# A change to a kernel

A Trainium2 kernel in Tile for eight cores. Each change is traced through the code before it is run; then its result is given, and at the end why.

## The inputs

From the reference program:

~~~python
kernel_name = 'mk_flamingo_gated_d1_seqx_r4_0bcec6'
~~~

The reference program's inputs, by name, type and shape, before any split over the cores:

~~~text
x: bfloat16 [2, 512, 1024]
ctx_4096: bfloat16 [2, 1024, 1024]
g_xattn: bfloat16 [1]
g_ffn: bfloat16 [1]
L0_xattn_x1_scale: bfloat16 [1]
L0_xattn_x1_zp: bfloat16 [1]
L0_xattn_x2_scale: bfloat16 [1]
L0_xattn_x2_zp: bfloat16 [1]
L0_ffn_W_base: bfloat16 [1024, 1024]
L0_ffn_b_base: bfloat16 [1024]
L0_ffn_W_gate: bfloat16 [8, 1024]
L0_ffn_W_thr: bfloat16 [1024]
L0_ffn_b_thr: bfloat16 [1]
L0_ffn_A_w: bfloat16 [8, 16, 1024]
L0_ffn_B_w: bfloat16 [8, 1024, 16]
~~~

## The kernel

This version passes the check below.

~~~python
from contextlib import ExitStack
import concourse.bass as bass
import concourse.tile as tile
from concourse import mybir
from concourse.masks import make_identity
from concourse.libnrt import (PhysicalAddress, logical_to_physical_core_id, get_dma_mask_from_physical)
F32 = mybir.dt.float32
BF = mybir.dt.bfloat16
U8 = mybir.dt.uint8
ALU = mybir.AluOpType
ACT = mybir.ActivationFunctionType
AX = mybir.AxisListType
ENG = mybir.EngineType
POOL = ENG.Pool
def input_shard_spec():
    return {
        "x": ("core_a", ("core_b", "hbm"), None),
        "ctx_4096": ("core_a", None, "hbm"),
        "L0_ffn_W_base": (("hbm", "core_b"), None),
        "L0_ffn_b_base": ("hbm",),
        "L0_ffn_B_w": (None, "hbm", None),
    }
def peers(arm):
    base = arm.logical - arm.logical % 8
    return arm.logical % 8, [PhysicalAddress.from_phys(logical_to_physical_core_id(base + r, arm.node_id_4))
                             for r in range(8)]
def kernel(tc, ins, outs):
    nc = tc.nc
    V, S, G, T = nc.vector, nc.scalar, nc.gpsimd, nc.tensor
    x, ctx = ins["x"], ins["ctx_4096"]
    W, b = ins["L0_ffn_W_base"], ins["L0_ffn_b_base"]
    Wg, Wt = ins["L0_ffn_W_gate"], ins["L0_ffn_W_thr"]
    A, B = ins["L0_ffn_A_w"], ins["L0_ffn_B_w"]
    out = outs[0]
    D = 1024
    with (
        tc.tile_pool(name="sb", bufs=1) as sb,
        tc.tile_pool(name="ps", bufs=2, space=bass.MemoryType.PSUM) as ps,
        tc.tile_pool(name="pa", bufs=1, space=bass.MemoryType.PSUM) as pa,
    ):
        manual = ExitStack()
        manual.enter_context(tc.manual_schedule(engines={ENG.PE, ENG.DVE, ENG.Activation, ENG.Pool, ENG.SP}))
        def sbt(shape, name, dt=BF):
            return sb.tile(shape, dt, name=name)
        xt = sbt([128, D], "xt")
        scal = sbt([128, 7], "scal")
        ctxt = sbt([128, 8, 512], "ctxt")
        def ld_scal(q, i):
            n = ["L0_xattn_x2_scale", "L0_xattn_x2_zp", "L0_xattn_x1_scale", "L0_xattn_x1_zp",
                 "g_xattn", "g_ffn", "L0_ffn_b_thr"][i]
            q.dma_start(out=scal[:, i:i + 1], in_=ins[n][:].unsqueeze(0).to_broadcast([128, 1]))
        def ld_ctx(k):
            nc.sync.dma_start(out=ctxt[:, 2 * k:2 * k + 2, :],
                              in_=ctx[0, k * 256:(k + 1) * 256, :].rearrange("(c p) d -> p c d", p=128))
        for h in range(2):
            nc.sync.dma_start(out=xt[:, h * 512:(h + 1) * 512], in_=x[0, :, h * 512:(h + 1) * 512])
        ld_ctx(0)
        ld_scal(nc.sync, 2)
        ld_scal(nc.sync, 3)
        for k in range(1, 4):
            ld_ctx(k)
        half = sbt([128, 1], "half", F32)
        V.memset(half[:], -0.5)
        dummy = sbt([128, 1], "dummy", F32)
        S.activation(out=dummy[:], in_=half[:], func=ACT.Tanh)
        apid = nc.scalar.partition_id()
        mine = [((apid // 2) % 2) * 256, 256 - ((apid // 2) % 2) * 256]
        At = sbt([128, D], "At")
        for h, off in enumerate([(apid % 2) * 512, 512 - (apid % 2) * 512]):
            nc.scalar.dma_start(out=At[:, h * 512:(h + 1) * 512],
                                in_=A[:, :, bass.ds(off, 512)].rearrange("e r d -> (e r) d"))
        pid = nc.sync.partition_id()
        quarters = [((pid // 2) % 2) * 256, 256 - ((pid // 2) % 2) * 256]
        offs = [(pid % 2) * 512, 512 - (pid % 2) * 512]
        Gt = sbt([9, D], "Gt")
        Wn = [sbt([128, 2, 512], f"Wn{h}") for h in range(2)]
        Bt = sbt([128, 8, 64], "Bt")
        row = sbt([128, 512], "row")
        def ld_w(h):
            nc.sync.dma_start(out=Wn[h][:], in_=W[:, bass.ds(offs[h], 512)].rearrange("(c p) d -> p c d", p=128))
        ld_w(0)
        for h in range(2):
            sl, src = slice(h * 512, (h + 1) * 512), bass.ds(offs[h], 512)
            nc.sync.dma_start(out=Gt[0:8, sl], in_=Wg[:, src])
            nc.sync.dma_start(out=Gt[8:9, sl], in_=Wt[src].unsqueeze(0))
        xo = [sbt([128, 512], f"xo{s}") for s in range(2)]
        q1T = [sbt([128, 8, 128], f"q1T{s}") for s in range(2)]
        x1 = [[sbt([128, 4, 128], f"x1_{s}{h}") for h in range(2)] for s in range(2)]
        ev = [[sbt([128, 8, 256], f"ev{s}{f}") for f in range(2)] for s in range(2)]
        WT = [[sbt([128, 4, 256], f"WT{f}{h}") for h in range(2)] for f in range(2)]
        shared = [*WT[1], row, xo[0], xo[1], q1T[1], x1[0][1], x1[1][1], *ev[0], *ev[1]]
        ones = sbt([128, 128], "ones")
        V.memset(ones[:], 1.0)
        zrow = sbt([128, 512], "zrow")
        V.memset(zrow[:], 0.0)
        floor = sbt([128, 9], "floor", F32)
        V.memset(floor[:], 0.0)
        V.memset(floor[:, 8:9], 1e-30)
        vv = [sbt([128, 18], f"vv{s}", F32) for s in range(2)]
        for v in vv:
            V.memset(v[:, 8:9], 0.0)
        AT = sbt([128, 8, 139], "AT")
        V.memset(AT[:, :, 137:138], 1.0 / D)
        V.memset(AT[:, :, 138:139], -1.0 / D)
        wsm = sbt([128, 130], "wsm")
        ms = [sbt([128, 128], f"ms{s}") for s in range(2)]
        msT = [sbt([128, 128], f"msT{s}") for s in range(2)]
        for t in (row, wsm, *ms, *msT):
            V.memset(t[:], 0.0)
        invD = sbt([128, 1], "invD")
        V.memset(invD[:], 1.0 / D)
        for i in (0, 1, 4):
            ld_scal(nc.gpsimd, i)
        ident = sbt([128, 128], "ident")
        make_identity(nc, ident[:])
        for i in (5, 6):
            ld_scal(nc.gpsimd, i)
        def bank(name):
            return pa.tile([128, 512], F32, name=name)
        def bank16(name, pool=pa):
            return pool.tile([128, 8, 128], BF, name=name)
        wb = bank("B1")
        def warm(n):
            for _ in range(n):
                T.matmul(wb[:], ones[:], zrow[:], start=True, stop=True)
        with tc.collective(replica_groups=[list(range(8))], shared_outs=[t[:] for t in shared], sems=17) as cc:
            sems = list(cc.sems)
            sx, sq, s10, s11, sw0, sw1, sws = sems[0:7]
            done, done_out = sems[7:9]
            arrivals = {(1, 0): [(sems[9], 0, 2, 16), (sems[10], 2, 4, 32), (sems[11], 4, 8, 32)], (1, 1): [(sems[12], 0, 8, 80)],
                        (0, 0): [(sems[13], 0, 2, 16), (sems[14], 2, 4, 32), (sems[15], 4, 8, 32)], (0, 1): [(sems[16], 0, 8, 80)]}
            def send(pp, me, dst, out_ap, in_ap, sem, local=None):
                cc.remote_dma(out_ap, in_ap, remote_sem=sem, pid=pp[dst].pnc, routing_id=pp[dst].rid,
                              local_sem=local or done,
                              dma_engine_mask=get_dma_mask_from_physical(pp[me].phys, pp[dst].phys))
            def swap(out_ap, in_ap, sem):
                for arm in tc.SwitchCoreId([POOL], n=512):
                    me, pp = peers(arm)
                    send(pp, me, me ^ 1, out_ap, in_ap, sem)
                cc.wait_inc(sem, 16, acquire=[out_ap])
            sc = sbt([128, 16], "sc", F32)
            u1 = sbt([128, D], "u1", U8)
            q1 = sbt([128, D], "q1")
            u2 = sbt([128, 8, 512], "u2", U8)
            q2 = sbt([128, 8, 512], "q2")
            st = sbt([128, 2, 6], "st", F32)
            mv = sbt([128, 8], "mv", F32)
            def p1(e, k, n=1):
                o, i = u2[:, k:k + n, :], ctxt[:, k:k + n, :]
                if e is S:
                    e.activation(out=o, in_=i, func=ACT.Identity, scale=sc[:, 7:8], bias=sc[:, 1:2])
                else:
                    e.tensor_scalar(out=o, in0=i, scalar1=sc[:, 7:8], scalar2=sc[:, 1:2], op0=ALU.mult, op1=ALU.add)
            def p2(e, k, n=1):
                o, i = q2[:, k:k + n, :], u2[:, k:k + n, :]
                if e is S:
                    e.activation(out=o, in_=i, func=ACT.Identity, bias=sc[:, 13:14])
                elif e is G:
                    e.tensor_scalar(out=o, in0=i, scalar1=1.0, scalar2=sc[:, 13:14], op0=ALU.mult, op1=ALU.add)
                else:
                    e.tensor_scalar(out=o, in0=i, scalar1=sc[:, 1:2], scalar2=None, op0=ALU.subtract)
            warm(15)
            for h in range(2):
                V.bn_stats(out=st[:, h, :], in_=xt[:, h * 512:(h + 1) * 512])
            V.bn_aggr(out=mv[:, 0:2], in_=st[:].rearrange("p a b -> p (a b)"))
            V.tensor_scalar_add(out=mv[:, 2:3], in0=mv[:, 1:2], scalar1=1e-5)
            G.tensor_tensor(out=mv[:, 3:4], in0=mv[:, 2:3], in1=half[:], op=ALU.pow)
            V.tensor_copy(out=sc[:, 0:2], in_=scal[:, 0:2])
            V.reciprocal(out=sc[:, 7:8], in_=sc[:, 0:1])
            V.tensor_copy(out=sc[:, 2:4], in_=scal[:, 2:4])
            V.tensor_scalar(out=sc[:, 13:14], in0=sc[:, 1:2], scalar1=-1.0, scalar2=None, op0=ALU.mult)
            V.reciprocal(out=sc[:, 4:5], in_=sc[:, 2:3])
            S.activation(out=sc[:, 9:10], in_=scal[:, 4:5], func=ACT.Tanh)
            p1(S, 0)
            p1(G, 1)
            p2(G, 1)
            V.tensor_tensor(out=mv[:, 4:5], in0=mv[:, 3:4], in1=sc[:, 4:5], op=ALU.mult)
            V.scalar_tensor_tensor(out=mv[:, 6:7], in0=mv[:, 0:1], scalar=mv[:, 4:5], in1=sc[:, 3:4],
                                   op0=ALU.mult, op1=ALU.subtract, reverse1=True)
            V.scalar_tensor_tensor(out=sc[:, 11:12], in0=sc[:, 2:3], scalar=sc[:, 0:1], in1=sc[:, 9:10],
                                   op0=ALU.mult, op1=ALU.mult)
            V.tensor_scalar(out=u1[:, 0:512], in0=xt[:, 0:512], scalar1=mv[:, 4:5], scalar2=mv[:, 6:7],
                            op0=ALU.mult, op1=ALU.add)
            S.activation(out=u1[:, 512:], in_=xt[:, 512:], func=ACT.Identity, scale=mv[:, 4:5], bias=mv[:, 6:7])
            p2(S, 0)
            for arm in tc.SwitchCoreId([POOL], n=512):
                me, pp = peers(arm)
                h = me % 2
                send(pp, me, me ^ 1, xo[1][:], xt[:, (1 - h) * 512:(2 - h) * 512], sx)
                send(pp, me, me, xo[0][:], xt[:, h * 512:(h + 1) * 512], sx)
            cc.wait_inc(sx, 32, acquire=[xo[0][:], xo[1][:]])
            p1(G, 2)
            p1(S, 4, 2)
            P = [[bank(f"{n}{i}") for i in range(2)] for n in "AB"]
            begun = {}
            def mm1(s, k, last=False):
                for m in range(4):
                    l = xo[s][:, m * 128:(m + 1) * 128] if k is None else q2[:, k, m * 128:(m + 1) * 128]
                    r = ident[:] if k is None else q1T[s][:, k, :]
                    T.matmul(P[s][m // 2][:, (m % 2) * 128:(m % 2 + 1) * 128], l, r, start=(s, m // 2) not in begun,
                             stop=last, skip_group_check=True)
                    begun[s, m // 2] = True
            def put_x1(s):
                own, sq_ = [t[:].rearrange("p a b -> p (a b)") for t in (x1[s][0], sqv[s][0])]
                V.tensor_copy(out=own[:, 0:256], in_=P[s][0][:, 0:256])
                S.activation(out=own[:, 256:], in_=P[s][1][:, 0:256], func=ACT.Copy)
                V.tensor_tensor(out=sq_[:, 0:256], in0=own[:, 0:256], in1=own[:, 0:256], op=ALU.mult)
                S.activation(out=sq_[:, 256:], in_=P[s][1][:, 0:256], func=ACT.Square)
            def tps(t, src, n):
                for j in range(8):
                    T.transpose(t[:, j, 0:n], src[:, j * 128:(j + 1) * 128], ident[0:n, 0:n])
            tq = []
            for h in range(2):
                sl = slice(h * 512, (h + 1) * 512)
                V.tensor_scalar(out=q1[:, sl], in0=u1[:, sl], scalar1=sc[:, 3:4], scalar2=sc[:, 11:12],
                                op0=ALU.subtract, op1=ALU.mult)
                t = bank16("tp", ps)
                tq.append(t)
                for j in range(4):
                    T.transpose(t[:, j, :], q1[:, (4 * h + j) * 128:(4 * h + j + 1) * 128], ident[:])
            tA = bank16("HG0")
            tps(tA, At, 128)
            for h in range(2):
                V.tensor_copy(out=q1T[0][:, 4 * h:4 * h + 4, :], in_=tq[h][:, 0:4, :])
            swap(q1T[1][:], q1T[0][:], sq)
            G.memset(Wn[1][0:1, 0, 0:1], 0.0)
            G.memset(Bt[0:1, 0, 0:1], 0.0)
            ld_w(1)
            for f in range(2):
                sl = bass.ds(quarters[f], 256)
                nc.sync.dma_start(out=Bt[64 * f:64 * f + 64], in_=B[:, sl, :].rearrange("e (p c) r -> p e (c r)", c=4))
                nc.sync.dma_start(out=row[1:2, f * 256:(f + 1) * 256], in_=b[sl].unsqueeze(0))
            p1(S, 6)
            p2(S, 6)
            p1(G, 3)
            p2(G, 3)
            p2(V, 2)
            p1(V, 7)
            p2(V, 4)
            p2(V, 5)
            p2(V, 7)
            S.activation(out=AT[:, :, 0:128], in_=tA[:], func=ACT.Copy)
            wsp = [sbt([128, 2], f"wsp{h}", F32) for h in range(2)]
            junk = sbt([128, 512], "junk")
            def share(out_ap, in_ap, sem):
                for arm in tc.SwitchCoreId([POOL], n=512):
                    me, pp = peers(arm)
                    send(pp, me, me ^ 2, out_ap, in_ap, sem)
                cc.wait_inc(sem, 16, acquire=[out_ap])
            def w_weights(h):
                w_transposes(h)
                share(WT[1][h][:], WT[0][h][:], [sw0, sw1][h])
            def w_transposes(h):
                t = ps.tile([128, 4, 2, 128], BF, name="tp")
                for kk in range(4):
                    for c in range(2):
                        T.transpose(t[:, kk, c, :], Wn[h][:, c, kk * 128:(kk + 1) * 128], ident[:])
                S.activation(out=WT[0][h][:].rearrange("p a b -> p (a b)"), in_=t[:].rearrange("p a b c -> p (a b c)"),
                             func=ACT.Copy)
            sqv = [[sbt([128, 4, 128], f"sqv{s}{h}") for h in range(2)] for s in range(2)]
            Bc = sbt([128, 4, 8, 16], "Bc")
            for k in (1, 0, 2, None):
                mm1(0, k)
            w_weights(0)
            for k in (4, 6, 5, 7):
                mm1(0, k)
            mm1(0, 3, last=True)
            tG = bank16("HG1")
            tps(tG, Gt, 9)
            put_x1(0)
            V.tensor_copy(out=AT[:, :, 128:136], in_=tG[:, :, 0:8])
            V.tensor_scalar(out=AT[:, :, 136:137], in0=tG[:, :, 8:9], scalar1=0.5, scalar2=None, op0=ALU.mult)
            swap(x1[1][1][:], x1[0][0][:], s11)
            ts1 = sbt([128, 4, 137], "ts1")
            ts2 = sbt([128, 2, 137], "ts2")
            G.tensor_tensor(out=ts1[:], in0=AT[:, 0:4, 0:137], in1=AT[:, 4:8, 0:137], op=ALU.add)
            G.tensor_tensor(out=ts2[:], in0=ts1[:, 0:2, :], in1=ts1[:, 2:4, :], op=ALU.add)
            for k in (None, 0, 1, 2, 3, 4, 5, 6):
                mm1(1, k)
            mm1(1, 7, last=True)
            S.activation(out=sc[:, 10:11], in_=scal[:, 5:6], func=ACT.Tanh)
            for c in range(2):
                S.activation(out=junk[:], in_=Wn[0][:, c, :], func=ACT.Copy, accum_out=wsp[0][:, c:c + 1])
            V.tensor_scalar(out=sc[:, 12:13], in0=scal[:, 6:7], scalar1=0.5, scalar2=None, op0=ALU.mult)
            V.reduce_sum(out=wsp[1][:], in_=Wn[1][:], axis=AX.X)
            V.tensor_add(out=wsm[:, 0:2], in0=wsp[0][:], in1=wsp[1][:])
            V.tensor_tensor(out=sqv[1][1][:], in0=x1[1][1][:], in1=x1[1][1][:], op=ALU.mult)
            put_x1(1)
            swap(x1[0][1][:], x1[1][0][:], s10)
            G.tensor_copy(out=Bc[:], in_=Bt[:].rearrange("p e (c r) -> p c e r", c=4))
            HG = [None, None]
            def hg(s, h, first):
                if first:
                    HG[s] = bank(f"HG{s}")
                for k in range(4 * h, 4 * h + 4):
                    T.matmul(HG[s][:, 0:139], x1[s][h][:, k % 4, :], AT[:, k, :], start=(first and k % 4 == 0),
                             stop=(not first and k % 4 == 3), skip_group_check=True)
            def sumsq(s):
                for k in range(8):
                    T.matmul(HG[s][:, 139:140], sqv[s][k // 4][:, k % 4, :], invD[:], start=False,
                             stop=(k == 7), skip_group_check=True)
            Y = {}
            def yw(s, f, lo=0, hi=8):
                if lo == 0:
                    Y[s, f] = bank({(1, 0): "A0", (1, 1): "B0", (0, 0): "B1", (0, 1): "A1"}[s, f])
                for k in range(lo, hi):
                    T.matmul(Y[s, f][:, 0:256], x1[s][k // 4][:, k % 4, :], WT[f][k // 4][:, k % 4, :],
                             start=(k == 0), stop=False, skip_group_check=True)
            R = [sbt([128, 512], f"R{s}") for s in range(2)]
            def resid(s):
                t = bank16(["HG1", "A1"][s])
                for m in range(4):
                    T.transpose(t[:, m, :], x1[s][0][:, m, :], ident[:])
                return t[:, 0:4, :].rearrange("p m d -> p (m d)")
            def put_resid(s, t):
                for q in range(2):
                    S.activation(out=R[s][:, bass.ds(mine[q], 256)], in_=t[:, q * 256:(q + 1) * 256], func=ACT.Copy)
            gv = [sbt([128, 16], f"gv{s}", F32) for s in range(2)]
            diag = [sbt([128, 128], f"diag{s}") for s in range(2)]
            hc = [sbt([128, 137], f"hc{s}", F32) for s in range(2)]
            hw = [sbt([128, 128], f"hw{s}") for s in range(2)]
            hwT = [sbt([128, 128], f"hwT{s}") for s in range(2)]
            def stats(s):
                g, H = gv[s], HG[s]
                yield V.tensor_scalar(out=g[:, 1:2], in0=H[:, 137:138], scalar1=H[:, 138:139], scalar2=H[:, 139:140],
                                      op0=ALU.mult, op1=ALU.add)
                yield V.tensor_scalar(out=g[:, 2:3], in0=g[:, 1:2], scalar1=0.0, scalar2=1e-5, op0=ALU.max, op1=ALU.add)
                G.tensor_tensor(out=g[:, 3:4], in0=g[:, 2:3], in1=half[:], op=ALU.pow)
                yield V.scalar_tensor_tensor(out=hc[s][:], in0=sA[:], scalar=H[:, 138:139], in1=H[:, 0:137],
                                             op0=ALU.mult, op1=ALU.add)
                yield V.reduce_max(out=g[:, 4:5], in_=hc[s][:, 128:136], axis=AX.X)
                yield V.tensor_scalar(out=hc[s][:, 128:136], in0=hc[s][:, 128:136], scalar1=g[:, 4:5], scalar2=None,
                                      op0=ALU.subtract)
                yield V.tensor_copy(out=ms[s][:, 0:1], in_=H[:, 138:139])
            def gate(s):
                g, v = gv[s], vv[s]
                S.activation(out=g[:, 7:8], in_=hc[s][:, 136:137], func=ACT.Tanh, scale=g[:, 3:4], bias=sc[:, 12:13])
                S.activation(out=v[:, 0:8], in_=hc[s][:, 128:136], func=ACT.Exp, scale=g[:, 3:4],
                             accum_out=g[:, 6:7])
                yield V.tensor_tensor(out=ms[s][:, 1:2], in0=g[:, 2:3], in1=g[:, 3:4], op=ALU.mult)
                yield V.tensor_scalar(out=g[:, 7:8], in0=g[:, 7:8], scalar1=0.0625, scalar2=0.0625,
                                      op0=ALU.mult, op1=ALU.add)
                yield V.tensor_tensor(out=g[:, 7:8], in0=g[:, 7:8], in1=g[:, 6:7], op=ALU.mult)
                yield V.scalar_tensor_tensor(out=v[:, 9:18], in0=v[:, 0:9], scalar=g[:, 7:8], in1=floor[:],
                                             op0=ALU.subtract, op1=ALU.max, accum_out=g[:, 8:9])
                yield V.reciprocal(out=g[:, 9:10], in_=g[:, 8:9])
                yield V.tensor_tensor(out=hw[s][:].rearrange("p (e r) -> p e r", e=8),
                                      in0=hc[s][:, 0:128].rearrange("p (e r) -> p e r", e=8),
                                      in1=v[:, 9:17].unsqueeze(2).to_broadcast([128, 8, 16]), op=ALU.mult)
                yield V.tensor_scalar(out=diag[s][:], in0=ident[:], scalar1=g[:, 9:10], scalar2=None, op0=ALU.mult)
                yield V.tensor_tensor(out=g[:, 12:13], in0=sc[:, 10:11], in1=g[:, 3:4], op=ALU.mult)
            def take(gen, n):
                for _ in range(n):
                    next(gen, None)
            def run(*gens):
                gens = list(gens)
                while gens:
                    for one in list(gens):
                        if next(one, None) is None:
                            gens.remove(one)
            def ms_rows(s):
                t = bank16("tp", ps)
                T.transpose(t[:, 0, :], ms[s][:], ident[:])
                S.activation(out=msT[s][0:2, :], in_=t[0:2, 0, :], func=ACT.Copy)
            def hw_rows(s):
                t = ps.tile([128, 512], F32, name="tp")
                T.matmul(t[:, 0:128], hw[s][:], diag[s][:], start=True, stop=True)
                V.tensor_copy(out=hwT[s][:], in_=t[:, 0:128])
            BT = sbt([128, 128, 4], "BT")
            BTf = BT[:].rearrange("p o c -> p (o c)")
            def means(s, f):
                sl = slice(f * 256, (f + 1) * 256)
                T.matmul(Y[s, f][:, 0:256], msT[s][:], row[:, sl], start=False, stop=False, skip_group_check=True)
            def low_rank(s, f):
                sl = slice(f * 256, (f + 1) * 256)
                T.matmul(Y[s, f][:, 0:256], hwT[s][:], BTf[:, sl], start=False, stop=True, skip_group_check=True)
            def finish(s, f):
                sl = slice(f * 256, (f + 1) * 256)
                e = ev[s][f]
                V.scalar_tensor_tensor(out=e[:, s, :], in0=Y[s, f][:, 0:256], scalar=gv[s][:, 12:13], in1=R[s][:, sl],
                                       op0=ALU.mult, op1=ALU.add)
                for arm in tc.SwitchCoreId([POOL], n=512):
                    me, pp = peers(arm)
                    if me == 0:
                        for sem, lo, hi, n in arrivals[s, f]:
                            cc.wait_inc(sem, n, acquire=[e[:, 1 ^ s, :] if hi == 2 else e[:, lo:hi, :]])
                    else:
                        (sem,) = [sem for sem, lo, hi, _ in arrivals[s, f] if lo <= me < hi]
                        send(pp, me, 0, e[:, me ^ s, :], e[:, s, :], sem, done_out)
                        if (s, f) == (0, 1):
                            n = get_dma_mask_from_physical(pp[me].phys, pp[0].phys).bit_count()
                            cc.wait_inc(done_out, 4 * n, acquire_for_writing=[ev[i][j][:, i, :] for i in (0, 1) for j in (0, 1)],
                                        block_collective=True)
            sA = sbt([128, 137], "sA", F32)
            w_transposes(1)
            hg(1, 0, True)
            hg(1, 1, False)
            sumsq(1)
            t = bank("A1")
            for k in range(2):
                T.matmul(t[:, 0:137], ones[:], ts2[:, k, :], start=(k == 0), stop=(k == 1))
            S.activation(out=sqv[0][1][:], in_=x1[0][1][:], func=ACT.Square)
            st1, st0, gt1, gt0 = stats(1), stats(0), gate(1), gate(0)
            share(WT[1][1][:], WT[0][1][:], sw1)
            take(st1, 2)
            V.tensor_copy(out=sA[:], in_=t[:, 0:137])
            run(st1)
            tB = bank16("tp", ps)
            for c in range(4):
                T.transpose(tB[:, c, :], Bc[:, c, :, :].rearrange("p e r -> p (e r)"), ident[:])
            tr = bank16("B1")
            for i in range(2):
                T.transpose(tr[:, i, :], wsm[:, i:i + 128], ident[:])
            S.activation(out=row[0:1, 0:256].rearrange("p (c n) -> p c n", c=2), in_=tr[0:1, 0:2, :], func=ACT.Copy)
            share(row[0:1, 256:512], row[0:1, 0:256], sws)
            hg(0, 0, True)
            hg(0, 1, False)
            sumsq(0)
            yw(1, 0, 0, 4)
            r1 = resid(1)
            take(gt1, 2)
            ms_rows(1)
            S.activation(out=BT[:].rearrange("p o c -> p c o"), in_=tB[:, 0:4, :], func=ACT.Copy, scale=2.0)
            yw(1, 0, 4, 8)
            put_resid(1, r1)
            take(st0, 2)
            take(gt1, 5)
            means(1, 0)
            take(st0, 1)
            hw_rows(1)
            take(st0, 3)
            take(gt1, 1)
            yw(1, 1, 0, 2)
            low_rank(1, 0)
            cc.wait_inc(done, 128, acquire_for_writing=[xt[:], q1T[0][:], x1[0][0][:], x1[1][0][:], WT[0][0][:], WT[0][1][:],
                                                        row[0:1, 0:256]], block_collective=True)
            finish(1, 0)
            yw(1, 1, 2, 8)
            means(1, 1)
            low_rank(1, 1)
            take(gt0, 4)
            finish(1, 1)
            run(gt0)
            yw(0, 0)
            ms_rows(0)
            hw_rows(0)
            r0 = resid(0)
            put_resid(0, r0)
            means(0, 0)
            yw(0, 1, 0, 2)
            low_rank(0, 0)
            finish(0, 0)
            yw(0, 1, 2, 8)
            means(0, 1)
            low_rank(0, 1)
            finish(0, 1)
        manual.close()
        oap = out[:, :, :]
        with tc.If(pid == 0):
            before = []
            for s, f in ((1, 0), (1, 1), (0, 0), (0, 1)):
                step = 131072 - 512 if s else 131072 + 512
                parts = [(oap.offset + s * 512 + (f ^ (lo // 2) % 2) * 256 + lo * 131072, step, 2, ev[s][f][:, lo:lo + 2, :])
                         for lo in (0, 2, 4, 6)]
                for off, stride, n, src in parts:
                    dst = bass.AP(oap.tensor, off, [[1024, 128], [stride, n], [1, 256]])
                    st_ = nc.sync.dma_start(out=dst, in_=src)
                    for other in before:
                        tc.declare_no_dep(st_.ins, other.ins, reason="the regions interleave but are disjoint")
                    before.append(st_)
~~~

## The check

Each version is built for the chip and then run in the instruction-level simulator with its race detector on. The run must end, and the outputs must be finite and agree with the reference within bounds. A version can fail by a data race, a semaphore race, a deadlock, NaN or inf, wrong values, a read of memory that it has not written, or a refusal by the build. The simulator fills memory that was never written with NaN and refuses most reads of bytes that still belong to an earlier tile. Tile gives a tile its slot at its first write; tiles of one tag take their slots in the order in which the code first writes them, while other ready work may be reordered; a deadlock over slots is found when the kernel is built.

## Change 1, to the kernel above

~~~diff
--- before.py
+++ after.py
@@ -123,12 +123,14 @@
         def warm(n):
             for _ in range(n):
                 T.matmul(wb[:], ones[:], zrow[:], start=True, stop=True)
-        with tc.collective(replica_groups=[list(range(8))], shared_outs=[t[:] for t in shared], sems=17) as cc:
+        with tc.collective(replica_groups=[list(range(8))], shared_outs=[t[:] for t in shared], sems=19) as cc:
             sems = list(cc.sems)
             sx, sq, s10, s11, sw0, sw1, sws = sems[0:7]
             done, done_out = sems[7:9]
-            arrivals = {(1, 0): [(sems[9], 0, 2, 16), (sems[10], 2, 4, 32), (sems[11], 4, 8, 32)], (1, 1): [(sems[12], 0, 8, 80)],
-                        (0, 0): [(sems[13], 0, 2, 16), (sems[14], 2, 4, 32), (sems[15], 4, 8, 32)], (0, 1): [(sems[16], 0, 8, 80)]}
+            cuts = {(1, 0): (0, 2, 4, 8), (1, 1): (0, 4, 8), (0, 0): (0, 2, 4, 8), (0, 1): (0, 4, 8)}
+            spare = iter(sems[9:19])
+            arrivals = {c: [(next(spare), lo, hi, 16 * (hi - lo - (lo == 0))) for lo, hi in zip(cut, cut[1:])]
+                        for c, cut in cuts.items()}
             def send(pp, me, dst, out_ap, in_ap, sem, local=None):
                 cc.remote_dma(out_ap, in_ap, remote_sem=sem, pid=pp[dst].pnc, routing_id=pp[dst].rid,
                               local_sem=local or done,
@@ -248,15 +250,21 @@
                     send(pp, me, me ^ 2, out_ap, in_ap, sem)
                 cc.wait_inc(sem, 16, acquire=[out_ap])
             def w_weights(h):
-                w_transposes(h)
+                t = ps.tile([128, 4, 2, 128], BF, name="tp")
+                w_transposes(h, t, 0, 4)
+                put_weights(h, t, 0, 4)
                 share(WT[1][h][:], WT[0][h][:], [sw0, sw1][h])
-            def w_transposes(h):
-                t = ps.tile([128, 4, 2, 128], BF, name="tp")
-                for kk in range(4):
+            def w_transposes(h, t, lo, hi):
+                for kk in range(lo, hi):
                     for c in range(2):
                         T.transpose(t[:, kk, c, :], Wn[h][:, c, kk * 128:(kk + 1) * 128], ident[:])
-                S.activation(out=WT[0][h][:].rearrange("p a b -> p (a b)"), in_=t[:].rearrange("p a b c -> p (a b c)"),
-                             func=ACT.Copy)
+            def put_weights(h, t, lo, hi, e=S):
+                o = WT[0][h][:, lo:hi, :].rearrange("p a b -> p (a b)")
+                i = t[:, lo:hi].rearrange("p a b c -> p (a b c)")
+                if e is S:
+                    S.activation(out=o, in_=i, func=ACT.Copy)
+                else:
+                    V.tensor_copy(out=o, in_=i)
             sqv = [[sbt([128, 4, 128], f"sqv{s}{h}") for h in range(2)] for s in range(2)]
             Bc = sbt([128, 4, 8, 16], "Bc")
             for k in (1, 0, 2, None):
@@ -314,7 +322,7 @@
                 return t[:, 0:4, :].rearrange("p m d -> p (m d)")
             def put_resid(s, t):
                 for q in range(2):
-                    S.activation(out=R[s][:, bass.ds(mine[q], 256)], in_=t[:, q * 256:(q + 1) * 256], func=ACT.Copy)
+                    S.activation(out=R[s][:, q * 256:(q + 1) * 256], in_=t[:, bass.ds(mine[q], 256)], func=ACT.Copy)
             gv = [sbt([128, 16], f"gv{s}", F32) for s in range(2)]
             diag = [sbt([128, 128], f"diag{s}") for s in range(2)]
             hc = [sbt([128, 137], f"hc{s}", F32) for s in range(2)]
@@ -326,12 +334,14 @@
                                       op0=ALU.mult, op1=ALU.add)
                 yield V.tensor_scalar(out=g[:, 2:3], in0=g[:, 1:2], scalar1=0.0, scalar2=1e-5, op0=ALU.max, op1=ALU.add)
                 G.tensor_tensor(out=g[:, 3:4], in0=g[:, 2:3], in1=half[:], op=ALU.pow)
-                yield V.scalar_tensor_tensor(out=hc[s][:], in0=sA[:], scalar=H[:, 138:139], in1=H[:, 0:137],
-                                             op0=ALU.mult, op1=ALU.add)
+                yield V.scalar_tensor_tensor(out=hc[s][:, 128:137], in0=sA[:, 128:137], scalar=H[:, 138:139],
+                                             in1=H[:, 128:137], op0=ALU.mult, op1=ALU.add)
                 yield V.reduce_max(out=g[:, 4:5], in_=hc[s][:, 128:136], axis=AX.X)
                 yield V.tensor_scalar(out=hc[s][:, 128:136], in0=hc[s][:, 128:136], scalar1=g[:, 4:5], scalar2=None,
                                       op0=ALU.subtract)
                 yield V.tensor_copy(out=ms[s][:, 0:1], in_=H[:, 138:139])
+                yield V.scalar_tensor_tensor(out=hc[s][:, 0:128], in0=sA[:, 0:128], scalar=H[:, 138:139],
+                                             in1=H[:, 0:128], op0=ALU.mult, op1=ALU.add)
             def gate(s):
                 g, v = gv[s], vv[s]
                 S.activation(out=g[:, 7:8], in_=hc[s][:, 136:137], func=ACT.Tanh, scale=g[:, 3:4], bias=sc[:, 12:13])
@@ -383,7 +393,8 @@
                     me, pp = peers(arm)
                     if me == 0:
                         for sem, lo, hi, n in arrivals[s, f]:
-                            cc.wait_inc(sem, n, acquire=[e[:, 1 ^ s, :] if hi == 2 else e[:, lo:hi, :]])
+                            there = ([e[:, 1 ^ s, :]] if lo == 0 else []) + ([e[:, max(lo, 2):hi, :]] if hi > 2 else [])
+                            cc.wait_inc(sem, n, acquire=there)
                     else:
                         (sem,) = [sem for sem, lo, hi, _ in arrivals[s, f] if lo <= me < hi]
                         send(pp, me, 0, e[:, me ^ s, :], e[:, s, :], sem, done_out)
@@ -392,18 +403,22 @@
                             cc.wait_inc(done_out, 4 * n, acquire_for_writing=[ev[i][j][:, i, :] for i in (0, 1) for j in (0, 1)],
                                         block_collective=True)
             sA = sbt([128, 137], "sA", F32)
-            w_transposes(1)
-            hg(1, 0, True)
-            hg(1, 1, False)
-            sumsq(1)
+            tw = ps.tile([128, 4, 2, 128], BF, name="tp")
+            hg(1, 1, True)
+            w_transposes(1, tw, 0, 2)
             t = bank("A1")
             for k in range(2):
                 T.matmul(t[:, 0:137], ones[:], ts2[:, k, :], start=(k == 0), stop=(k == 1))
-            S.activation(out=sqv[0][1][:], in_=x1[0][1][:], func=ACT.Square)
+            hg(1, 0, False)
+            sumsq(1)
+            w_transposes(1, tw, 2, 4)
+            put_weights(1, tw, 0, 2)
+            V.tensor_copy(out=sA[:], in_=t[:, 0:137])
+            put_weights(1, tw, 2, 4)
             st1, st0, gt1, gt0 = stats(1), stats(0), gate(1), gate(0)
             share(WT[1][1][:], WT[0][1][:], sw1)
-            take(st1, 2)
-            V.tensor_copy(out=sA[:], in_=t[:, 0:137])
+            take(st1, 3)
+            V.tensor_tensor(out=sqv[0][1][:], in0=x1[0][1][:], in1=x1[0][1][:], op=ALU.mult)
             run(st1)
             tB = bank16("tp", ps)
             for c in range(4):
@@ -428,7 +443,7 @@
             means(1, 0)
             take(st0, 1)
             hw_rows(1)
-            take(st0, 3)
+            take(st0, 4)
             take(gt1, 1)
             yw(1, 1, 0, 2)
             low_rank(1, 0)
~~~

### Trace

1. Hunks in order.
   - `sems=17` becomes 19. `arrivals` is generated from `cuts`, with count `16 * (hi - lo - (lo == 0))`.
   - `w_transposes` takes its tile and a kk range, and `put_weights` does the evacuation (tag "tp", `WT[0][h]`).
   - `put_resid` moves the register offset from the output `R[s]` to the PSUM input `t`.
   - `stats` splits the `hc` write into columns 128:137 and 0:128, so there are seven yields.
   - `finish` builds the acquire list `there`.
   - The block before `share(WT[1][1]...)` is reordered: `hg(1, 1, True)` first, transposes in two halves, bank A1 sum in between, `sqv[0][1]` moved to VectorE.
   - `take(st0, 3)` becomes 4.

2. Semaphore slots. `cuts` has 3 + 2 + 3 + 2 = 10 intervals and `sems[9:19]` has 10 entries. Indices 0 to 8 are used as before. No name is shared and `next(spare)` does not run out.

3. Counts, computed interval by interval.
   - (1,0) and (0,0): (0,2) gives 16·(2−0−1) = 16; (2,4) gives 32; (4,8) gives 16·4 = 64.
   - (1,1) and (0,1): (0,4) gives 16·3 = 48; (4,8) gives 64.
   - The old constants were 16, 32 and 32, and a single 80 for (0,8).

   The last interval disagrees: 64 against 32. Is one of them not the true sum of increments?

4. How much does one send add? `send` passes `dma_engine_mask=get_dma_mask_from_physical(pp[me].phys, pp[dst].phys)`. The sender's own completion wait in `finish` is `n = get_dma_mask_from_physical(pp[me].phys, pp[0].phys).bit_count()` followed by `cc.wait_inc(done_out, 4 * n, ...)`. The four sends of one core therefore add the bit count of the mask each, and this count depends on the pair. The Trainium skill's DMA page describes a completion semaphore as counting the engines that finish, which fits a masked DMA adding one per engine used.
   - For near pairs the value is 16: `swap` and `share` wait for 16 per send, and `done` waits for 128 over the eight sends (two on `sx`, one each on `sq`, `s11`, `s10`, `sw0`, `sw1`, `sws`).
   - For cores 4 to 7 the old constants fix it: 32 over four senders is 8 each.
   - Cross-check with 80 over cores 1 to 7: 3·16 + 4·8 = 48 + 32 = 80. Both old constants give the same rule.

   If each far send added 16, the old totals would be 64 and 112. The waits for 32 and 80 would then pass before all rows had landed, leaving an unordered read by the output stores in a kernel that passes under the race detector. So 8 per far sender is the reading that holds.

5. Tracing the new wait. On core 0, `finish(1, 0)` runs `cc.wait_inc(sem, n, acquire=there)` for (0,2) at 16: core 1 adds 16 and it is met. For (2,4) at 32: cores 2 and 3 add 16 each and it is met. For (4,8) at 64: cores 4, 5, 6 and 7 each pick this semaphore by `lo <= me < hi` and send once, adding 8 each, so it ends at 32. Each `finish` call has its own semaphores, so nothing else adds to this one. 32 < 64, and the wait never ends.

   Core 0's Pool queue stops there. The output stores read `ev[1][0][:, 4:8]`, which that wait acquires, so they cannot follow. The same shortfall would occur in (1,1), (0,0) and (0,1).

6. Acquire lists. For (0,2), `there` is `e[:, 1 ^ s, :]` only. For (0,4) it adds `e[:, 2:4]`. For (2,4) and (4,8), `max(lo, 2):hi` gives 2:4 and 4:8. Every remote row is covered exactly once and the locally written `e[:, s]` is left out. This part is sound.

7. `put_resid`. `mine` is [0, 256] or [256, 0]. For 256 the old form set R[256:512] = t[0:256] and R[0:256] = t[256:512]; the new form sets R[0:256] = t[256:512] and R[256:512] = t[0:256]. The permutation is its own inverse, so the values agree. ScalarE reads bf16 PSUM at offsets 0 or 512 bytes, which are element aligned.

8. `stats` yields: variance, clamp, hc 128:137, max, subtract, ms, hc 0:128, making 7. `st0` is advanced 2 + 1 + 4 = 7. `st1` gets 3 and then `run` takes the rest. `hw` reads `hc[s][:, 0:128]` in the sixth gate step: for s=1 that is after `run(st1)`, for s=0 after the last take. `sA` is written before `take(st1, 3)`. Each half has one PSUM tensor input plus a PSUM pointer scalar, as the old single write had.

9. The reordered PE block. `hg(1, 1, True)` has start at k=4 and clears the HG1 bank's bits. `hg(1, 0, False)` accumulates on columns 0:139 with stop at k=3. `sumsq(1)` finds column 139 clear, so its first matmul overwrites. Could the transposes in between clear these bits? They write the "tp" bank, and the sum writes A1; the skill's PSUM page confines a first-matmul clear to the output's own bank. A1's earlier `P[0][1]` was evacuated in `put_x1(0)`.

   `tw` takes one of two "tp" slots, and its predecessors, `tq` and the tile of `w_weights(0)`, have been read. Both `put_weights` calls are traced after all eight transposes, so there is no read beside a PE write to that bank. `share` follows them.

10. `sqv[0][1]` on VectorE reads `x1[0][1]`, acquired by the s10 swap. The peer's send needs only `put_x1(1)`, which is earlier on its VectorE queue, so no cycle forms. `sumsq(0)` reads it later.

11. Weighing. The reordering, the split and the residual permutation all close. The hand-written counts 32 and 80 encoded eight increments per far sender, and the generated count assumes sixteen for all. The (4,8) wait of 64 against at most 32 is certain on every schedule and is met first in `finish(1, 0)` on core 0. The forecast is a hang.

Verdict before the run: it deadlocks (chance of passing: 4 in 100).

### Result

The version deadlocked.

~~~text
concourse.bass_interp.DeadlockException: Deadlock detected!
 Core 0 deadlocked waiting for Sem96 (barrier_Pool_Activation_PE_DVE_SP_gather), sem=3 is_ge 4 in instruction I-18498
 Core 0 deadlocked waiting for Sem97 (barrier_Pool_Activation_PE_DVE_SP_release), sem=0 is_ge 1 in instruction I-18490
~~~

## Trying a fix

Steps 4 and 5 found this: sends from cores 4 to 7 add 8 each, so (4, 8) gains 32, not 64. On core 0 the gather Sem96 stays at 3 of 4; likely SP is missing, held at its output stores. The repair must count 8 per far sender in `arrivals`.

~~~diff
--- before.py
+++ after.py
@@ -130,5 +130,6 @@
             cuts = {(1, 0): (0, 2, 4, 8), (1, 1): (0, 4, 8), (0, 0): (0, 2, 4, 8), (0, 1): (0, 4, 8)}
             spare = iter(sems[9:19])
-            arrivals = {c: [(next(spare), lo, hi, 16 * (hi - lo - (lo == 0))) for lo, hi in zip(cut, cut[1:])]
+            arrivals = {c: [(next(spare), lo, hi, sum(16 if r < 4 else 8 for r in range(max(lo, 1), hi)))
+                             for lo, hi in zip(cut, cut[1:])]
                         for c, cut in cuts.items()}
             def send(pp, me, dst, out_ap, in_ap, sem, local=None):
~~~

The sum gives 16, 32 and 32 for the cuts (0, 2, 4, 8), and 48 and 32 for (0, 4, 8). These match the old totals of 80 for each quarter, so every announced count is reached exactly when its rows have landed. Ten semaphores are still drawn. The remaining risk is a fault that the hang hid in the reordered PE block, the split of `hc` or the residual read at a register offset; the trace found none there. Chance of passing: 90 in 100.

The patched version passed the check.

The pass confirms the sums 16, 32, 32 and 48, 32 and bears out 8 per far sender in the simulator; the patched version was not run on a chip. The patch cures the fault and gives up no cut or overlap. It keeps 16 and 8 as literals, though `send` takes its mask from the pair. A core numbering with other masks would need `bit_count()` sums, and the literal 16s in `swap` and `share` and the 128 on `done` rest on the same assumption. That SP was the missing engine stays a guess.

## Why change 1 failed

The deciding rule comes from the code: a remote send adds as many increments as its mask has bits, and that number depends on the pair of cores. The hand-written constants protected these lines before the change, because they already held the sum over each interval's senders.

Without `block_collective`, `cc.wait_inc` on the slots used here only declares a count. The accesses that depend on it are core 0's output stores on the sync queue, and the first to starve in code order is the (1, 0) store of rows 4:6. A chip would be harmed too: the count cannot be reached there, and the Trainium skill's page on debugging hangs lists unsatisfiable semaphore waits as a cause of hangs. A chip was not run.

The trace in hindsight. The forecast of a hang was right, by the right count; steps 3 to 5 decided it. Step 5 is false in "Core 0's Pool queue stops there": this `cc.wait_inc` has no `block_collective`, so it executes nothing; the sync-queue stores of `ev` wait instead. Step 11 repeats it with "is met first in `finish(1, 0)` on core 0"; the count is only declared there, and the first blocked access in code order is the store of `ev[1][0][:, 4:6]`. Step 10 is inexact where it puts `put_x1(1)` on the VectorE queue: `own[:, 256:]` is written by `S.activation`. That write too comes earlier in the code, on the ScalarE queue, so its conclusion stands. Step 4 inferred 8 per far sender from the old constants, since the mask function's body is not printed; the patched version, which uses 8, passed. The pass also found no fault in the generator order, `there`, the residual permutation and the reordered PE block as they stand together in the simulator; none of them was run alone.

To carry over. When hand-written arrival counts are replaced by a formula, work out what each sender adds and check that the formula gives the sum over the senders of every interval. One division by the number of senders is not enough where they differ, as in 80 over seven, because a masked remote send may add a different count for each pair of cores.
